# A change to a kernel

A Trainium2 kernel in Tile. Each change is traced through the code before it is run; then its result is given, and at the end why.

## The inputs

From the reference program:

~~~python
kernel_name = 'mk_gnn_resnorm_d4_gnn_r16_b4ee9a'
~~~

The reference program's inputs, by name, type and shape:

~~~text
x: float32 [6250, 128]
src: int32 [200000]
dst: int32 [200000]
edge_attr_3: float32 [200000, 3]
edge_weight1: float32 [200000, 1]
L0_gnn_t_emb: float32 [128]
L0_gnn_g1: float32 [128]
L0_gnn_bn1: float32 [128]
L0_gnn_W1: float32 [128, 128]
L0_gnn_b1: float32 [128]
L0_gnn_Wt1: float32 [128, 128]
L0_gnn_bt1: float32 [128]
L0_gnn_g2: float32 [128]
L0_gnn_bn2: float32 [128]
L0_gnn_W2: float32 [128, 128]
L0_gnn_b2: float32 [128]
L0_gnn_Wt2: float32 [128, 128]
L0_gnn_bt2: float32 [128]
L1_gnn_W: float32 [128, 128]
L1_gnn_att_src: float32 [4, 32]
L1_gnn_att_dst: float32 [4, 32]
L1_gnn_bias: float32 [128]
L2_gnn_Wq: float32 [128, 128]
L2_gnn_bq: float32 [128]
L2_gnn_Wk: float32 [128, 128]
L2_gnn_bk: float32 [128]
L2_gnn_Wv: float32 [128, 128]
L2_gnn_bv: float32 [128]
L2_gnn_We1: float32 [128, 1]
L2_gnn_be1: float32 [128]
L2_gnn_We2: float32 [8, 128]
L2_gnn_be2: float32 [8]
L2_gnn_Wo: float32 [128, 128]
L2_gnn_bo: float32 [128]
L2_gnn_ln_g: float32 [128]
L2_gnn_ln_b: float32 [128]
L3_gnn_W_msg: float32 [256, 128]
L3_gnn_b_msg: float32 [128]
L3_gnn_W_upd: float32 [256, 128]
L3_gnn_b_upd: float32 [128]
~~~

## The kernel

This version passes the check below. Parts that the changes do not touch are left out, as marked.

~~~python
import math
from contextlib import ExitStack
import concourse.bass as bass
import concourse.tile as tile
from concourse import mybir
from concourse._compat import with_exitstack
from concourse.masks import make_identity
F32 = mybir.dt.float32
I32 = mybir.dt.int32
BF16 = mybir.dt.bfloat16
AF = mybir.ActivationFunctionType
# ... lines 12 to 17 stand in the diff
P = 128
N = 6250
E = 200000
C = 128
NB = 49
NL = N - (NB - 1) * P
NK = NB + 1
T = 1568
TL = E - (P - 1) * T
G = 4
GE = G * P
NG = (P * T + NK * (GE - 1)) // GE
NC = NG * G
# ... lines 31 to 43 stand in the diff
    def pool(self, stack, name, bufs=1, space=None):
        kw = {} if space is None else {"space": space}
        return stack.enter_context(self.tc.tile_pool(name=name, bufs=bufs, **kw))
    def row(self, pool, ap, n, name):
        t = pool.tile([P, n], F32, name=name)
        self.nc.sync.dma_start(t, bass.AP(tensor=ap.tensor, offset=ap.offset, ap=[[0, P], [1, n]]))
        return t
    def col(self, pool, ap, name):
        t = pool.tile([P, 1], F32, name=name)
        self.nc.sync.dma_start(t, bass.AP(tensor=ap.tensor, offset=ap.offset, ap=[[1, P], [1, 1]]))
# ... lines 54 to 58 left out
    def weight_t(self, pool, ap, name):
        nc, n = self.nc, ap.shape[0]
        t = pool.tile([P, n], F32, name=name)
        with self.tc.tile_pool(name="wt", bufs=1) as sb, self.tc.tile_pool(name="wtp", bufs=1, space=PSUM) as ps:
# ... lines 63 to 70 left out
    def edges(self, cols, g, u):
        return cols[:, bass.ds((g + u) * G, G)]
    def block(self, table, g, u, engines=(DVE,)):
        return self.nc.values_load(
            table[0:1, bass.ds(g + u, 1)],
            engines=list(engines),
            min_val=0,
            max_val=NK - 1,
            skip_runtime_bounds_check_because="it is clamped where it is made",
# ... lines 80 to 82 left out
        st = pool.tile([P, G], I32, name=name + "_idx")
# ... lines 84 to 114 left out
        st = pool.tile([P, NB, 6], F32, name="ln_st")
# ... lines 116 to 151 left out
    def constants(self):
        nc = self.nc
        c = self.const = self.pool(self.ctx, "const")
        self.ident = c.tile([P, P], F32, name="ident")
        make_identity(nc, self.ident)
        self.iota = c.tile([P, P], F32, name="iota")
        nc.gpsimd.iota(self.iota, pattern=[[1, P]], base=0, channel_multiplier=0, allow_small_or_imprecise_dtypes=True)
        self.ones = c.tile([P, P], F32, name="ones")
        nc.vector.memset(self.ones, 1.0)
# ... lines 161 to 179 stand in the diff
        nc.gpsimd.iota(low, pattern=[[0, 1]], base=0, channel_multiplier=1)
        nc.vector.tensor_single_scalar(low, low, 15, op=ALU.bitwise_and)
        nc.vector.tensor_scalar(self.spare, low, -1.0, float(NONE - LAST), op0=ALU.mult, op1=ALU.add)
        self.any = c.tile([P, 1], F32, name="any")
        nc.vector.tensor_scalar_add(self.any, self.node, -float(LAST))
        odd = c.tile([P, 1], I32, name="odd")
        nc.gpsimd.iota(odd, pattern=[[0, 1]], base=0, channel_multiplier=1)
        nc.vector.tensor_single_scalar(odd, odd, 1, op=ALU.bitwise_and)
        self.sign = c.tile([P, 1], F32, name="sign")
        nc.vector.tensor_scalar(self.sign, odd, -2.0, 1.0, op0=ALU.mult, op1=ALU.add)
    def pcol(self):
        t = self.const.tile([P, 1], F32, name="pcol")
        self.nc.gpsimd.iota(t, pattern=[[0, 1]], base=0, channel_multiplier=1, allow_small_or_imprecise_dtypes=True)
        return t
    def given(self, pool, ap, pad, dtype, name):
        nc = self.nc
        t = pool.tile([P, T], dtype, name=name)
        nc.vector.memset(t, pad)
# ... lines 198 to 205 stand in the diff
            pool, mpool, pa, pb = with_
            n = a.shape[1] * a.shape[2] if len(a.shape) == 3 else a.shape[1]
            def like(pool, name):
                t = pool.tile([P, n], F32, name=name)
# ... lines 210 to 212 left out
            nc.scalar.copy(t, pa)
        nc.vector.tensor_tensor(out=lo, in0=a, in1=b, op=ALU.min)
        nc.vector.tensor_tensor(out=hi, in0=a, in1=b, op=ALU.max)
        if with_ is not None:
            nc.vector.copy_predicated(pa, m.bitcast(I32), pb)
            nc.vector.copy_predicated(pb, m.bitcast(I32), t)
# ... lines 219 to 229 stand in the diff
                d[:, :], d, 13, None, op0=ALU.logical_shift_left
            )
# ... lines 232 to 287 stand in the diff
            if load is not None:
                cl = sb.tile([P, M], F32, name="cl")
                wk = self.pool(st, "swk", 2)
                early = st.enter_context(ExitStack())
                mk = self.pool(early, "smk", 2, PSUM)
            def step(f, g, cols, d, l, mirror=False):
# ... lines 294 to 296 left out
                if load is not None:
                    w = [wk, mk, *self.pairs(l[:, cols], d)]
# ... lines 299 to 303 left out
            def turned(f, l, hf):
                out = []
                for a, name in ((f, "turn"), (l, "turn_l")):
                    if a is None:
                        continue
                    p = psa.tile([P, HM], F32, name=name)
                    for q in range(HB):
                        nc.tensor.transpose(
                            p[:, q * P : (q + 1) * P], a[:, hf * HM + q * P : hf * HM + (q + 1) * P], self.ident
                        )
# ... lines 314 to 324 stand in the diff
            psa = self.pool(st, "spa", 2, PSUM)
            for k in range(12, 19):
                j = k - 12
                d = 1 << j
                for hf, cols in enumerate(halves):
                    ps = turned(cur, load, hf)
                    p = ps[0]
                    o = tmp.tile([P, HM // 2], F32, name="other")
                    w = None
                    if load is not None:
                        nc.scalar.copy(cl[:, cols], ps[1])
                    if k < 18:
                        pv = p.rearrange("p (m e s d) -> p m e s d", e=2, s=2, d=d)
                        ov = o.rearrange("p (m e d) -> p m e d", e=2, d=d)
                        to = ca[:, cols].rearrange("p (m e s d) -> p m e s d", e=2, s=2, d=d)
# ... lines 340 to 373 left out
                ends = []
                for hf, cols in enumerate(halves):
# ... lines 376 to 383 left out
                    nc.scalar.copy(ov, b)
                    if load is not None:
                        nc.scalar.copy(load[:, cols], ps[1])
                    ends.append((a, ov))
                for hf, cols in enumerate(halves):
                    a, ov = ends[hf]
                    w = None if load is None else (wk, mk, *self.pairs(load[:, cols], 64))
                    self.swap(a, ov, *self.pairs(nxt[:, cols], 64), w)
                    u, v = nxt, cur
                    for q in range(5, -1, -1):
# ... lines 394 to 400 stand in the diff
        b = pool.tile([P, M], BF16, name="pl_b")
        nc.vector.tensor_single_scalar(d, k, LAST, op=ALU.bitwise_and)
        nc.vector.tensor_scalar(v, d, float(LAST), -200.0, op0=ALU.is_equal, op1=ALU.mult)
# ... lines 404 to 472 stand in the diff
        key = sc.tile([P, P * QB], F32, name="key")
        with ExitStack() as st:
            sb = self.pool(st, "so")
            zero = sb.tile([P, NB * P], F32, name="zero")
# ... lines 477 to 492 stand in the diff
                nc.gpsimd.iota(
                    pos, pattern=[[1, M]], base=0, channel_multiplier=M, allow_small_or_imprecise_dtypes=True
                )
                run = sb.tile([P, M], F32, name="run")
                cnt = sb.tile([P, M], F32, name="cnt")
                nc.vector.tensor_mul(cnt, ne[:, :M], pos)
                nc.vector.tensor_tensor_scan(run, cnt, cnt, 0.0, op0=ALU.max, op1=ALU.max)
                ps = self.pool(s2, "srp", 1, PSUM)
                pr = ps.tile([1, P], F32, name="pr")
                nc.tensor.transpose(pr, run[:, M - 1 : M], self.ident)
# ... lines 503 to 513 left out
                pt = self.pool(s2, "srt", 3, PSUM)
                keyv = key.rearrange("p (r q) -> p q r", q=QB)
                numv = num.rearrange("p (r q) -> p q r", q=QB)
                for q in range(0, QB, 4):
                    for a, to, eng in ((kx[:, 1:], keyv, "v"), (cnt, numv, "a")):
                        p = pt.tile([P, 4, P], F32, name="to_c2")
                        for k in range(4):
                            nc.tensor.transpose(p[:, k, :], a[:, (q + k) * P : (q + k + 1) * P], self.ident)
                        if eng == "v":
                            nc.vector.tensor_copy(to[:, q : q + 4, :], p)
                        else:
                            nc.scalar.activation(to[:, q : q + 4, :], p, AF.Copy, scale=-1.0)
# ... lines 526 to 543 stand in the diff
                    )
                    t2 = sb.tile([P, n], I32, name="t2")
# ... lines 546 to 560 stand in the diff
                        d = nc.gpsimd.indirect_dma_start(
                            out=cells,
                            out_offset=bass.IndirectOffsetOnAxis(ap=adr[:, q : q + 1], axis=0),
                            in_=num[:, q : q + 1],
                            in_offset=None,
# ... lines 566 to 606 stand in the diff
            ps = self.pool(st, "dgp", 1, PSUM)
            mk = self.pool(st, "dgm", 6)
            d = self.given(sb, i["dst"], PADKEY, I32, "dg_d")
            b = sb.tile([P, T], BF16, name="dg_b")
            l = sb.tile([P, T], F32, name="dg_l")
            t = sb.tile([P, T], I32, name="dg_t")
            nc.vector.tensor_single_scalar(t, d, 7, op=ALU.logical_shift_right)
            nc.vector.tensor_copy(b, t)
            nc.vector.tensor_single_scalar(t, d, P - 1, op=ALU.bitwise_and)
            nc.vector.tensor_copy(l, t)
            it = sb.tile([P, P], BF16, name="dg_i")
            nc.vector.tensor_copy(it, self.iota)
            W = T // 8
            p = ps.tile([P, NB], F32, name="dg_ps")
            for q in range(0, T, W):
                m = sb.tile([P, NB, W], BF16, name="dg_m", bufs=2)
                for k in range(NB):
                    nc.vector.tensor_scalar(m[:, k, :], b[:, q : q + W], float(k), None, op0=ALU.is_equal)
                for k in range(W):
                    oh = mk.tile([P, P], BF16, name="dg_oh")
# ... lines 627 to 633 stand in the diff
            sb = self.pool(st, "mm", 2)
            ps = self.pool(st, "mmp", 4, PSUM)
            for b in range(NB + len(stages)):
                if b < NB:
# ... lines 638 to 652 left out
        st = pool.tile([P, 6], F32, name="nm_st")
# ... lines 654 to 666 left out
        held = {}
# ... lines 668 to 677 left out
    def layer0(self, x, deg, front):
        nc, i = self.nc, self.i
        with ExitStack() as st:
# ... lines 681 to 705 left out
            with self.tc.tile_pool(name="l0n", bufs=1) as ln:
                self.layernorm(ln, x, h, gain1, bn1)
            self.dense(h, [(w1, lambda b, p: nc.vector.tensor_scalar_mul(hw[:, b, :], p, dinv[:, b : b + 1]))])
            tmp = self.pool(st, "l0t", 3)
            ps = self.pool(st, "l0q", 2, PSUM)
            def first(b, p):
# ... lines 712 to 716 left out
            def second(b, p):
# ... lines 718 to 731 left out
    def layer1_front(self, pool):
# ... lines 733 to 737 left out
        def begin(st):
            cs = self.pool(st, "l1c")
            w = self.weight(cs, i["L1_gnn_W"], "w")
            both = cs.tile([P, 2, C], F32, name="both")
# ... lines 742 to 751 left out
            tmp = cs.tile([P, 2, C], F32, name="l1_tmp")
# ... lines 753 to 770 left out
        return begin
    def layer1(self, x, deg, edges):
        nc, i = self.nc, self.i
        H, D = 4, 34
# ... lines 775 to 781 stand in the diff
            acc = sb.tile([P, NK, H * D], F32, name="acc")
            av = acc[:, :NB, :].rearrange("p b (h d) -> p b h d", d=D)
            nc.gpsimd.memset(acc, 0.0)
            acc_f = acc.rearrange("p b f -> p (b f)")
            tab_f = tab.rearrange("p b k h -> p (b k h)")
            with ExitStack() as s2:
                cs = self.pool(s2, "l1k")
                hsel = cs.tile([BH, H], F32, name="hsel")
                nc.gpsimd.iota(
                    hsel, pattern=[[1, H]], base=BH, channel_multiplier=-1, allow_small_or_imprecise_dtypes=True
                )
                hi = cs.tile([BH, H], I32, name="hi")
# ... lines 794 to 797 left out
                nc.gpsimd.iota(
                    gsel, pattern=[[-H, BG]], base=0, channel_multiplier=1, allow_small_or_imprecise_dtypes=True
# ... lines 800 to 804 left out
                with self.tc.tile_pool(name="l1s", bufs=1, space=PSUM) as ps:
# ... lines 806 to 819 left out
                def fetch(t):
# ... lines 821 to 823 left out
                    for u in range(BG):
# ... lines 825 to 838 left out
                        blk = self.block(table, g, 0)
# ... lines 840 to 844 left out
                    to = bp.tile([P, BC, 2 * H], F32, name="to")
# ... lines 846 to 851 left out
                def greatest(t, got, to):
                    nonlocal run
                    g0 = t * BG
                    fl = bp.tile([BH, GE + 1], F32, name="fl")
# ... lines 856 to 865 left out
                    sc = bp.tile([P, G, BG, H], F32, name="sc")
# ... lines 867 to 928 left out
                def sums(t, got, wt, fo):
                    for u in range(BG):
# ... lines 931 to 941 left out
                        sc = wk.tile([P, H], F32, name="scale")
                        nc.vector.tensor_scalar_add(sc, p[:, H * D :], 1.0)
                        blk = self.block(table, g, 0)
# ... lines 945 to 948 left out
                NT = NG // BG
                cur = fetch(0)
                for t in range(NT):
                    got, to = cur
                    top, old = greatest(t, got, to)
                    wt, fo = weights(t, got, to, top, old)
                    if t + 1 < NT:
                        cur = fetch(t + 1)
                    sums(t, got, wt, fo)
            with ExitStack() as s2:
                cs = self.pool(s2, "l1e")
                bias = self.row(cs, i["L1_gnn_bias"], C, "bias")
# ... lines 961 to 971 left out
                for b in range(NB):
                    hv = h[:, b, :].rearrange("p (h d) -> p h d", h=H)
                    shape = [P, H, F]
                    nc.vector.tensor_mul(
                        hv,
                        hr[:, b, :].rearrange("p (h d) -> p h d", d=D)[:, :, :F],
                        own[:, b, :].unsqueeze(2).to_broadcast(shape),
                    )
                    nc.vector.tensor_add(hv, hv, av[:, b, :, :F])
                    nc.vector.tensor_mul(hv, hv, r[:, b, :].unsqueeze(2).to_broadcast(shape))
                nc.vector.tensor_add(h, h, bias[:, None, :].to_broadcast([P, NB, C]))
# ... lines 983 to 985 left out
    def layer2(self, x, edges):
        nc, i = self.nc, self.i
        H, D = 8, C // 8
        W = H * (D + 1)
# ... lines 990 to 996 stand in the diff
            rows = dram.tile([NB * P, R], F32, name="kv_rows")
            NT = NG // BG
            w1 = self.col(sb, i["L2_gnn_We1"], "w1")
# ... lines 1000 to 1017 left out
            begin = sb.tile([NT, 2], I32, name="begin")
# ... lines 1019 to 1062 left out
            def load(g0):
# ... lines 1064 to 1109 left out
                pb = pb1.tile([P, GE], F32, name="pb")
# ... lines 1111 to 1193 left out
            bf = wk.tile([NT, 2], F32, name="bf")
# ... lines 1195 to 1211 left out
            pr = pb1.tile([P, GE], F32, name="pb")
# ... lines 1213 to 1223 left out
        with self.tc.tile_pool(name="cut", bufs=1) as sb:
# ... lines 1225 to 1239 left out
    def layer2_end(self, x, acc, scale, H, D):
        nc, i = self.nc, self.i
        shape = [P, NB, C]
        with ExitStack() as s2:
# ... lines 1244 to 1262 left out
            def add(b, p):
# ... lines 1264 to 1266 left out
            with self.tc.tile_pool(name="l2n", bufs=1) as ln:
# ... lines 1268 to 1270 left out
    def layer3(self, x, deg):
        nc, i = self.nc, self.i
        with ExitStack() as st:
# ... lines 1274 to 1278 left out
            both = sb.tile([P, 2 * C], F32, name="w_both")
# ... lines 1280 to 1292 left out
            tmp = self.pool(st, "l3t", 3)
            ps = self.pool(st, "l3q", 2, PSUM)
            full = {}
            def end(b, p):
                v = full[b] = tmp.tile([P, C], F32, name="full", bufs=4)
# ... lines 1298 to 1307 left out
            self.product(y, end, self.projection(tmp, ps, x, both, take))
    def run(self, layers=4):
        nc, i = self.nc, self.i
        x = self.const.tile([P, NB, C], F32, name="x")
        nc.vector.memset(x[:, NB - 1, :], 0.0)
        full = (NB - 1) * P
        nc.sync.dma_start(x[:, : NB - 1, :], i["x"][:full, :].rearrange("(b p) f -> p b f", p=P))
        nc.sync.dma_start(x[:NL, NB - 1, :], i["x"][full:, :])
        self.rows = self.pool(self.ctx, "rows", 1, DRAM).tile([NB * P, C], F32, name="rows")
        oc = self.pool(self.ctx, "out")
        dram = self.pool(self.ctx, "edges", 1, DRAM)
        with ExitStack() as held:
# ... lines 1320 to 1328 stand in the diff
                self.layer1(x, deg, into)
        if layers > 2:
            self.layer2(x, outof)
        if layers > 3:
            self.layer3(x, deg)
# ... lines 1334 to 1358 left out
~~~

## The check

Each version is built for the chip and then run in the instruction-level simulator with its race detector on. The run must end, and the outputs must be finite and agree with the reference within bounds. A version can fail by a data race, a semaphore race, a deadlock, NaN or inf, wrong values, a read of memory that it has not written, or a refusal by the build. The simulator fills memory that was never written with NaN and refuses most reads of bytes that still belong to an earlier tile. Tile gives a tile its slot at its first write; tiles of one tag take their slots in the order in which the code first writes them, while other ready work may be reordered; a deadlock over slots is found when the kernel is built. The race detector takes semaphore waits and drains, with what follows from them, as order. Queue order serves between TensorE's matmuls and transposes, except in the row-tile case below; on another engine it does not order a compute instruction's write after an earlier compute instruction's read, whatever the distance. It also counts as data races, when nothing orders them, two engines on one PSUM bank and 32-partition quadrant, reads included; two matmuls from different row tiles of one tiling mode into one bank and quadrant; and two Pool instructions in which different Q7 cores both read or both write the same 16 partitions, the cores being counted from each operand's start partition. A wait on an engine's compute instruction covers its earlier compute instructions. Most reads of SBUF or PSUM bytes last written under another tensor's name are refused, padding included.

## Change 1, to the kernel above

~~~diff
--- before.py
+++ after.py
@@ -12,6 +12,7 @@
 ALU = mybir.AluOpType
 AX = mybir.AxisListType
 DVE = mybir.EngineType.DVE
+SP = mybir.EngineType.SP
 ACT = mybir.EngineType.Activation
 PSUM = bass.MemoryType.PSUM
 DRAM = bass.MemoryType.DRAM
@@ -31,13 +32,14 @@
 U = 9
 M = 2048
 QB = M // P
+NS = (E + P - 1) // P
 KEYBIT = 0x40000000
 LAST = 8191
 NONE = NB * P - 1
 PADKEY = NB * P + P - 1
 PADLOC = -73.0
 BIG = 1e30
-assert NL + 16 <= P and NG % U == 0 and T + NB * G <= M and NC <= P * QB
+assert NL + 16 <= P and NG % U == 0 and NC <= P * QB and T <= M
 class Gnn:
     def __init__(self, ctx, tc, ins, out):
         self.ctx, self.tc, self.nc, self.i, self.out = ctx, tc, tc.nc, ins, out
@@ -161,19 +163,20 @@
         self.before = c.tile([P, P], F32, name="before")
         self.node = self.pcol()
         nc.vector.tensor_scalar(self.before, self.iota, self.node, None, op0=ALU.is_gt)
-        self.place = c.tile([P, NB, G], F32, name="place")
-        nc.gpsimd.iota(
-            self.place, pattern=[[0, NB], [P, G]], base=0, channel_multiplier=1, allow_small_or_imprecise_dtypes=True
-        )
-        self.fill = c.tile([P, NB, G], I32, name="fill")
-        nc.gpsimd.iota(self.fill, pattern=[[1, NB], [0, G]], base=0, channel_multiplier=0)
+        self.begins = c.tile([P, NB], F32, name="begins")
+        nc.gpsimd.iota(self.begins.bitcast(I32), pattern=[[1, NB]], base=0, channel_multiplier=0)
         nc.vector.tensor_scalar(
-            self.fill,
-            self.fill,
+            self.begins.bitcast(I32),
+            self.begins.bitcast(I32),
             20,
-            KEYBIT | (P - 1) << 13 | LAST,
+            KEYBIT | (1 << 20) - 1,
             op0=ALU.logical_shift_left,
             op1=ALU.bitwise_or,
+        )
+        nc.vector.tensor_scalar_mul(self.begins, self.begins, -1.0)
+        self.groups4 = c.tile([P, 4 * P], F32, name="groups4")
+        nc.gpsimd.iota(
+            self.groups4, pattern=[[1, 4 * P]], base=0, channel_multiplier=0, allow_small_or_imprecise_dtypes=True
         )
         self.spare = c.tile([P, 1], F32, name="spare")
         low = c.tile([P, 1], I32, name="low4")
@@ -198,8 +201,6 @@
         nc.sync.dma_start(t[: P - 1, :], ap[: (P - 1) * T].rearrange("(p t) -> p t", t=T))
         nc.sync.dma_start(t[P - 1 : P, :TL], ap[(P - 1) * T :].rearrange("(p t) -> p t", p=1))
         return t
-    def groups(self):
-        return self.tc.For_i(0, NG, U)
     def swap(self, a, b, lo, hi, with_=None):
         nc = self.nc
         if with_ is not None:
@@ -219,11 +220,11 @@
     def pairs(self, ap, d):
         v = ap.rearrange("p (m two d) -> p m two d", two=2, d=d)
         return v[:, :, 0, :], v[:, :, 1, :]
-    def keys(self, sb, ps, first, second, beside):
+    def keys(self, sb, first, second):
         nc, i = self.nc, self.i
         k = sb.tile([P, M], F32, name="k0")
         ki = k.bitcast(I32)
-        with self.tc.tile_pool(name="ks", bufs=1) as tmp, self.tc.tile_pool(name="km", bufs=3) as mk:
+        with self.tc.tile_pool(name="ks", bufs=1) as tmp:
             d = self.given(tmp, i[first], LAST, I32, "kd")
             s = self.given(tmp, i[second], LAST, I32, "ksrc")
             nc.vector.tensor_scalar(
@@ -232,56 +233,101 @@
             nc.vector.tensor_tensor(out=s, in0=s, in1=d, op=ALU.bitwise_or)
             nc.vector.tensor_single_scalar(ki[:, :T], s, KEYBIT, op=ALU.bitwise_or)
             nc.vector.memset(ki[:, T:], KEYBIT | LAST << 13 | LAST)
-            nc.vector.tensor_single_scalar(d, d, 20, op=ALU.logical_shift_right)
-            bf = tmp.tile([P, T], BF16, name="kb")
-            nc.vector.tensor_copy(bf, d)
-            if beside:
-                w = P
-                cs = tmp.tile([P, NB], F32, name="kcs")
-                for b in range(0, NB, 7):
-                    m = mk.tile([P, 7, T], BF16, name="kmask7", bufs=1)
-                    for q in range(7):
-                        nc.vector.tensor_scalar(m[:, q, :], bf, float(b + q), None, op0=ALU.is_equal)
-                    nc.vector.tensor_reduce(out=cs[:, b : b + 7], in_=m, axis=AX.X, op=ALU.add)
-            else:
-                one = tmp.tile([P, 1], BF16, name="kone")
-                nc.vector.memset(one, 1.0)
-                w = T // 14
-                cp = ps.tile([w, NB], F32, name="kcp")
-                for b in range(NB):
-                    m = mk.tile([P, T], BF16, name="kmask")
-                    nc.vector.tensor_scalar(m, bf, float(b), None, op0=ALU.is_equal)
-                    for q in range(14):
-                        nc.tensor.matmul(
-                            cp[:, b : b + 1], m[:, q * w : (q + 1) * w], one, start=q == 0, stop=q == 13
-                        )
-                cs = tmp.tile([w, NB], F32, name="kcs")
-                nc.vector.tensor_copy(cs, cp)
-            tp = ps.tile([P, NB], F32, name="ktp")
-            nc.tensor.matmul(tp, self.ones[:w, :], cs, start=True, stop=True)
-            r = tmp.tile([P, NB], I32, name="kr")
-            nc.vector.tensor_scalar(r, tp, -1.0, float(1 << 20), op0=ALU.mult, op1=ALU.add)
-            nc.vector.tensor_single_scalar(r, r, GE - 1, op=ALU.bitwise_and)
-            rf = tmp.tile([P, NB], F32, name="krf")
-            nc.vector.tensor_copy(rf, r)
-            need = tmp.tile([P, NB, G], F32, name="kneed")
-            nc.vector.tensor_tensor(
-                out=need, in0=self.place, in1=rf.unsqueeze(2).to_broadcast([P, NB, G]), op=ALU.is_lt
+        return k
+    def counts(self, pool, k):
+        nc = self.nc
+        c = pool.tile([P, NK], F32, name="counts")
+        nc.vector.memset(c[:, 0:1], float(M))
+        with self.tc.tile_pool(name="ct", bufs=1) as tmp:
+            junk = tmp.tile([P, M], BF16, name="ct_sign")
+            for b in range(NB):
+                nc.scalar.activation(
+                    junk, k, AF.Sign, bias=self.begins[:, b : b + 1], accum_out=c[:, b + 1 : b + 2]
+                )
+        return c
+    def plan(self, pool, c, table, of):
+        nc = self.nc
+        begin = pool.tile([1, 4 * P], I32, name=of + "_begin")
+        blk = pool.tile([P, M // GE], F32, name=of + "_blk")
+        fill = pool.tile([P, M // GE], I32, name=of + "_fill")
+        with ExitStack() as st:
+            tmp = self.pool(st, "pn")
+            ps = self.pool(st, "pnp", 1, PSUM)
+            both = tmp.tile([P, NB], F32, name="pn_both")
+            nc.vector.tensor_sub(both, c[:, :NB], c[:, 1:])
+            pl = ps.tile([NB, 2], F32, name="pn_len")
+            nc.tensor.matmul(pl[:, 0:1], both, self.ones[:, 0:1], start=True, stop=True)
+            n = tmp.tile([NB, 1], I32, name="pn_n")
+            nc.vector.tensor_scalar(n, pl[:, 0:1], 0.5, float(GE - 1), op0=ALU.mult, op1=ALU.add)
+            nc.vector.tensor_single_scalar(n, n, GE.bit_length() - 1, op=ALU.logical_shift_right)
+            nf = tmp.tile([NB, 1], F32, name="pn_nf")
+            nc.vector.tensor_copy(nf, n)
+            w = tmp.tile([NB, 2], F32, name="pn_w")
+            nc.vector.memset(w[:, 0:1], 1.0)
+            ln = tmp.tile([NB, 1], F32, name="pn_ln")
+            nc.vector.tensor_scalar_mul(ln, pl[:, 0:1], 0.5)
+            nc.vector.scalar_tensor_tensor(w[:, 1:2], nf, -float(GE), ln, op0=ALU.mult, op1=ALU.add)
+            nc.tensor.matmul(pl[:, 1:2], self.before[:NB, :NB], nf, start=True, stop=False)
+            nc.tensor.matmul(pl[:, 1:2], self.ident[:NB, :NB], nf, start=False, stop=True)
+            e = tmp.tile([NB, 1], F32, name="pn_e")
+            nc.vector.tensor_copy(e, pl[:, 1:2])
+            m = tmp.tile([NB, 4 * P], F32, name="pn_m")
+            nc.vector.tensor_scalar(m, self.groups4[:NB, :], e, None, op0=ALU.is_ge)
+            pb = ps.tile([1, 4 * P], F32, name="pn_pb")
+            nc.tensor.matmul(pb, w[:, 0:1], m, start=True, stop=True)
+            nc.vector.tensor_copy(table, pb)
+            po = ps.tile([1, 4 * P], F32, name="pn_po")
+            nc.tensor.matmul(po, w[:, 1:2], m, start=True, stop=True)
+            nc.vector.scalar_tensor_tensor(
+                begin, self.groups4[0:1, :], float(GE), po, op0=ALU.mult, op1=ALU.add
             )
-            nc.vector.copy_predicated(
-                ki[:, T : T + NB * G],
-                need.rearrange("p b g -> p (b g)").bitcast(I32),
-                self.fill.rearrange("p b g -> p (b g)"),
+            pp = ps.tile([P, M // GE], F32, name="pn_pp")
+            k = M // GE
+            for q in range(k):
+                nc.tensor.matmul(pp[:, q : q + 1], m[:, q :: k], w[:, 0:1], start=True, stop=True)
+            nc.vector.tensor_copy(blk, pp)
+            nc.vector.tensor_copy(fill, pp)
+            nc.vector.tensor_scalar(
+                fill,
+                fill,
+                20,
+                KEYBIT | (P - 1) << 13 | LAST,
+                op0=ALU.logical_shift_left,
+                op1=ALU.bitwise_or,
             )
-        return k
-    def sort(self, sb, out, first, second, load=None):
+        return begin, blk, fill
+    def spread(self, begin, flat, to):
+        nc = self.nc
+        k = M // GE
+        for g in range(NG):
+            r = nc.values_load(
+                begin[0:1, g : g + 1],
+                engines=[SP],
+                min_val=0,
+                max_val=P * M - GE,
+                skip_runtime_bounds_check_because="no group begins later than if all before it were full",
+            )
+            nc.sync.dma_start(
+                to[g // k : g // k + 1, :, g % k * GE : (g % k + 1) * GE],
+                flat[:, bass.ds(r, GE)].unsqueeze(0),
+            )
+    def filled(self, k, blk, fill):
+        nc = self.nc
+        q = M // GE
+        with self.tc.tile_pool(name="fl", bufs=2) as pool:
+            for u in range(q):
+                part = k[:, u * GE : (u + 1) * GE]
+                b = pool.tile([P, GE], I32, name="fl_b")
+                off = pool.tile([P, GE], F32, name="fl_off")
+                nc.vector.tensor_scalar(b, part, 20, 63, op0=ALU.logical_shift_right, op1=ALU.bitwise_and)
+                nc.vector.tensor_scalar(off, b, blk[:, u : u + 1], None, op0=ALU.not_equal)
+                nc.vector.copy_predicated(part, off.bitcast(I32), fill[:, u : u + 1].to_broadcast([P, GE]))
+    def sort(self, sb, out, cur, load=None):
         nc = self.nc
         HM, HB = M // 2, QB // 2
         halves = [slice(hf * HM, (hf + 1) * HM) for hf in range(2)]
         with ExitStack() as st:
-            with self.tc.tile_pool(name="kps", bufs=1, space=PSUM) as ps:
-                cur = self.keys(sb, ps, first, second, load is not None)
-            nxt = sb.tile([P, M], F32, name="k1")
+            given, nxt = cur, sb.tile([P, M], F32, name="k1")
             ca = sb.tile([P, M], F32, name="ca")
             cb = sb.tile([P, M], F32, name="cb")
             tmp = self.pool(st, "stm", 2)
@@ -314,11 +360,13 @@
                     out.append(p)
                 return out
             nc.vector.tensor_scalar(nxt, cur, self.sign, None, op0=ALU.mult)
-            cur, nxt = nxt, cur
+            cur, nxt = nxt, ca
             for k in range(1, 12):
                 for q in range(k - 1, -1, -1):
                     step(cur, nxt, slice(0, M), 1 << q, load, q == k - 1)
                     cur, nxt = nxt, cur
+            assert nxt is ca
+            nxt = given
             if load is not None:
                 early.close()
                 mk = wk
@@ -394,7 +442,10 @@
                         step(u, out if k == 18 and q == 0 else v, cols, 1 << q, load)
                         u, v = v, u
                 cur, nxt = u, v
-    def places(self, pool, k, to):
+    def places(self, k, to):
+        with self.tc.tile_pool(name="pl", bufs=1) as pool:
+            self.places_in(pool, k, to)
+    def places_in(self, pool, k, to):
         nc = self.nc
         d = pool.tile([P, M], I32, name="pl_d")
         v = pool.tile([P, M], F32, name="pl_v")
@@ -404,69 +455,126 @@
         nc.vector.tensor_scalar(d, k, 13, P - 1, op0=ALU.logical_shift_right, op1=ALU.bitwise_and)
         nc.vector.tensor_add(b, v, d)
         nc.scalar.dma_start(to.rearrange("(p k) e -> p (k e)", p=P), b)
-    def group_blocks(self, pool, k, table):
-        nc = self.nc
-        tg = pool.tile([P, M // GE], I32, name="tg")
-        nc.vector.tensor_scalar(tg, k[:, :M:GE], 20, 63, op0=ALU.logical_shift_right, op1=ALU.bitwise_and)
-        nc.vector.tensor_scalar_min(tg, tg, float(NK - 1))
-        nc.scalar.dma_start(table, tg)
-    def outgoing(self, c, dram):
+    def ordered(self, ic, oc, st, dram, deg):
         nc, i = self.nc, self.i
-        table = c.tile([1, 4 * P], I32, name="out_table")
+        flat1 = dram.tile([1, P * M], F32, name="in_flat")
+        flat2 = dram.tile([2, P * M], F32, name="out_flat")
+        pp = self.pool(st, "plan")
+        table1 = ic.tile([1, 4 * P], I32, name="in_table")
+        table2 = oc.tile([1, 4 * P], I32, name="out_table")
+        cnt = self.adjacency(st, flat1, pp)
+        with ExitStack() as s2:
+            kp = self.pool(s2, "kp").tile([P, 1, M + 1], F32, name="kp")
+            nc.vector.memset(kp.bitcast(I32), KEYBIT | LAST << 13 | LAST)
+            begin1, blk1, fill1 = self.plan(pp, cnt, table1, "in")
+            self.spread(begin1, flat1, kp[:, :, 1:])
+            so = self.pool(s2, "os")
+            k = so.tile([P, M], F32, name="ok")
+            l = so.tile([P, M], F32, name="ol")
+            nc.vector.memset(l[:, :], 0.0)
+            e = i["edge_weight1"].rearrange("e o -> (e o)")
+            nc.scalar.dma_start(l[: P - 1, :T], e[: (P - 1) * T].rearrange("(p t) -> p t", t=T))
+            nc.scalar.dma_start(l[P - 1 : P, :TL], e[(P - 1) * T :].rearrange("(p t) -> p t", p=1))
+            with self.tc.tile_pool(name="og0", bufs=1) as sb:
+                k0 = self.keys(sb, "src", "dst")
+                cnt = self.counts(pp, k0)
+                self.degrees(deg)
+                begin2, blk2, fill2 = self.plan(pp, cnt, table2, "out")
+                with self.tc.tile_pool(name="ogs", bufs=1) as sb:
+                    self.sort(sb, k, k0, l)
+            nc.scalar.dma_start(flat2[0, :].rearrange("(p t) -> p t", p=P), k)
+            nc.scalar.dma_start(flat2[1, :].rearrange("(p t) -> p t", p=P), l)
+            into = self.incoming(ic, dram, kp[:, 0, :], blk1, fill1)
+            kl = self.pool(s2, "kl").tile([P, 2, M], F32, name="kl")
+            nc.vector.memset(kl.bitcast(I32), KEYBIT | LAST << 13 | LAST)
+            self.spread(begin2, flat2, kl)
+            outof = self.outgoing(oc, dram, kl, blk2, fill2)
+        return (table1, *into), (table2, *outof)
+    def by_chunk(self, ps, k, to):
+        nc = self.nc
+        v = to.rearrange("p (r q) -> p q r", q=QB)
+        for q in range(0, QB, 4):
+            p = ps.tile([P, 4, P], F32, name="bc_ps")
+            for j in range(4):
+                nc.tensor.transpose(p[:, j, :], k[:, (q + j) * P : (q + j + 1) * P], self.ident)
+            nc.scalar.copy(v[:, q : q + 4, :], p)
+    def named(self, ps, k, loc, idx, row):
+        nc = self.nc
+        with self.tc.tile_pool(name="nm", bufs=1) as pool:
+            t = pool.tile([P, P * QB], F32, name="nm_k")
+            self.by_chunk(ps, k, t)
+            s = pool.tile([P, NC], I32, name="nm_s")
+            inv = pool.tile([P, NC], F32, name="nm_inv")
+            kk = t.bitcast(I32)[:, :NC]
+            nc.vector.tensor_single_scalar(s, kk, LAST, op=ALU.bitwise_and)
+            nc.vector.tensor_scalar(inv, s, float(LAST), None, op0=ALU.is_equal)
+            nc.vector.scalar_tensor_tensor(idx, inv, row, s, op0=ALU.mult, op1=ALU.add)
+            nc.vector.tensor_scalar(s, kk, 13, P - 1, op0=ALU.logical_shift_right, op1=ALU.bitwise_and)
+            nc.vector.scalar_tensor_tensor(loc, inv, -200.0, s, op0=ALU.mult, op1=ALU.add)
+    def outgoing(self, c, dram, kl, blk, fill):
+        nc = self.nc
         loc = c.tile([P, NC], F32, name="out_loc")
         idx = c.tile([P, NC], I32, name="out_idx")
         length = c.tile([P, NC], F32, name="out_len")
         lengths = dram.tile([M * P // GE, GE], F32, name="out_lengths")
         place = dram.tile([M * P // GE, GE], BF16, name="out_place")
-        with ExitStack() as st:
-            sb = self.pool(st, "og")
-            k = sb.tile([P, M], F32, name="ok")
-            l = sb.tile([P, M], F32, name="ol")
-            nc.vector.memset(l[:, :], 0.0)
-            e = i["edge_weight1"].rearrange("e o -> (e o)")
-            nc.scalar.dma_start(l[: P - 1, :T], e[: (P - 1) * T].rearrange("(p t) -> p t", t=T))
-            nc.scalar.dma_start(l[P - 1 : P, :TL], e[(P - 1) * T :].rearrange("(p t) -> p t", p=1))
-            with self.tc.tile_pool(name="ogs", bufs=1) as so:
-                self.sort(so, k, "src", "dst", l)
-            sb = self.pool(st, "oge")
-            self.group_blocks(sb, k.bitcast(I32), table)
+        k, l = kl[:, 0, :], kl[:, 1, :]
+        with self.tc.tile_pool(name="oge", bufs=1) as sb, self.tc.tile_pool(name="ogp", bufs=2, space=PSUM) as ps:
+            self.filled(k.bitcast(I32), blk, fill)
             nc.scalar.dma_start(lengths.rearrange("(p k) e -> p (k e)", p=P), l)
-            self.places(sb, k.bitcast(I32), place)
-            ps = self.pool(st, "ogp", 2, PSUM)
-            kt = sb.tile([P, P * QB], I32, name="okt")
-            lt = sb.tile([P, P * QB], F32, name="olt")
-            keyv = kt.rearrange("p (r q) -> p q r", q=QB)
-            lenv = lt.rearrange("p (r q) -> p q r", q=QB)
+            self.places(k.bitcast(I32), place)
+            self.named(ps, k, loc, idx, self.any)
+            t = sb.tile([P, P * QB], F32, name="ot")
+            self.by_chunk(ps, l, t)
+            nc.vector.tensor_copy(length, t[:, :NC])
+        return loc, idx, length, lengths, place
+    def incoming(self, c, dram, kp, blk, fill):
+        nc = self.nc
+        loc = c.tile([P, NC], F32, name="in_loc")
+        idx = c.tile([P, NC], I32, name="in_idx")
+        first = c.tile([P, P * QB], F32, name="in_first")
+        flags = dram.tile([1 << 18], F32, name="in_flags")
+        same = dram.tile([1 << 18], F32, name="in_same")
+        place = dram.tile([M * P // GE, GE], BF16, name="in_place")
+        ends = dram.tile([2, M * P // GE], F32, name="in_ends")
+        with self.tc.tile_pool(name="ex", bufs=1) as sb, self.tc.tile_pool(name="exp", bufs=2, space=PSUM) as ps:
+            ki = kp.bitcast(I32)
+            self.filled(ki[:, 1:], blk, fill)
+            nc.vector.memset(kp[:, 0:1], 0.0)
+            nc.scalar.dma_start(kp[1:P, 0:1], kp[: P - 1, M : M + 1])
+            self.places(ki[:, 1:], place)
+            self.named(ps, kp[:, 1:], loc, idx, self.spare)
+            dk = sb.tile([P, M + 1], I32, name="dk")
+            nc.vector.tensor_single_scalar(dk, ki, 13, op=ALU.logical_shift_right)
+            new = sb.tile([P, M], F32, name="new")
+            nc.vector.tensor_tensor(out=new, in0=dk[:, 1:], in1=dk[:, :M], op=ALU.not_equal)
+            nc.vector.tensor_scalar_mul(new, new, -BIG)
+            rst = sb.tile([P, M], F32, name="rst")
+            nc.vector.memset(rst, 0.0)
+            nc.vector.memset(rst[:, ::GE], BIG)
+            cum = sb.tile([P, M], F32, name="cum")
+            nc.vector.tensor_tensor_scan(cum, rst, new, 0.0, op0=ALU.add, op1=ALU.min)
+            nc.scalar.dma_start(flags.rearrange("(p t) -> p t", p=P), new)
+            nc.scalar.dma_start(same.rearrange("(p t) -> p t", p=P), cum)
+            with nc.allow_non_contiguous_dma(reason="a thousand words, once"):
+                nc.scalar.dma_start(ends[0, :].rearrange("(p k) -> p k", p=P), cum[:, GE - 1 :: GE])
+                nc.scalar.dma_start(ends[1, :].rearrange("(p k) -> p k", p=P), new[:, ::GE])
+            low = sb.tile([P, 1], F32, name="low")
+            nc.vector.memset(low, -BIG)
+            fv = first.rearrange("p (r q) -> p q r", q=QB)
             for q in range(0, QB, 4):
-                for a, to in ((k, keyv), (l, lenv)):
-                    p = ps.tile([P, 4, P], F32, name="og_ps")
-                    for j in range(4):
-                        nc.tensor.transpose(p[:, j, :], a[:, (q + j) * P : (q + j + 1) * P], self.ident)
-                    if a is k:
-                        nc.vector.tensor_copy(to[:, q : q + 4, :], p.bitcast(I32))
-                    else:
-                        nc.scalar.copy(to[:, q : q + 4, :], p)
-            nc.scalar.copy(length, lt[:, :NC])
-            s = sb.tile([P, NC], I32, name="os")
-            inv = sb.tile([P, NC], F32, name="oinv")
-            kk = kt[:, :NC]
-            nc.vector.tensor_single_scalar(s, kk, LAST, op=ALU.bitwise_and)
-            nc.vector.tensor_scalar(inv, s, float(LAST), None, op0=ALU.is_equal)
-            nc.vector.scalar_tensor_tensor(idx, inv, self.any, s, op0=ALU.mult, op1=ALU.add)
-            nc.vector.tensor_scalar(s, kk, 13, P - 1, op0=ALU.logical_shift_right, op1=ALU.bitwise_and)
-            nc.vector.scalar_tensor_tensor(loc, inv, -200.0, s, op0=ALU.mult, op1=ALU.add)
-        return table, (loc, idx, length, lengths, place)
-    def adjacency(self, c, hold, dram):
+                p = ps.tile([P, 4, P], F32, name="ex_ps")
+                for k in range(4):
+                    nc.tensor.transpose(p[:, k, :], new[:, (q + k) * P : (q + k + 1) * P], self.ident)
+                nc.scalar.activation(fv[:, q : q + 4, :], p, AF.Identity, scale=-1.0, bias=low)
+        return loc, idx, first, flags, same, place, ends
+    def adjacency(self, hold, flat, counted):
         nc, tc = self.nc, self.tc
         self.adj = self.pool(self.ctx, "adj", 1, DRAM).tile([NB, P, 64 * P], F32, name="adj")
         cells = self.adj.rearrange("b s (k o) -> (b s k) o", o=1)
-        table = c.tile([1, 4 * P], I32, name="in_table")
-        loc = c.tile([P, NC], F32, name="in_loc")
-        idx = c.tile([P, NC], I32, name="in_idx")
-        CR = NC // QB + 1
         sc = self.pool(hold, "sc")
         num = sc.tile([P, P * QB], F32, name="num")
-        adr = sc.tile([P, NC], I32, name="adr")
+        adr = sc.tile([P, NS], I32, name="adr")
         top = ExitStack()
         sc = self.pool(top, "sk")
         kx = sc.tile([P, M + 2], F32, name="kx")
@@ -477,16 +585,17 @@
             nc.gpsimd.memset(zero, 0.0)
             with ExitStack() as s2:
                 with tc.tile_pool(name="srt", bufs=1) as so:
-                    self.sort(so, kx[:, 1 : M + 1], "dst", "src")
+                    k0 = self.keys(so, "dst", "src")
+                    cnts = self.counts(counted, k0)
+                    self.sort(so, kx[:, 1 : M + 1], k0)
                 for b in range(NB):
                     nc.sync.dma_start(self.adj[b, :, : NB * P], zero)
                 nc.vector.memset(kx[:, 0:1], 0.0)
                 nc.vector.memset(kx[:, M + 1 : M + 2], 0.0)
                 nc.scalar.dma_start(kx[1:P, 0:1], kx[: P - 1, M : M + 1])
                 nc.scalar.dma_start(kx[: P - 1, M + 1 : M + 2], kx[1:P, 1:2])
-                ki = kx.bitcast(I32)
+                nc.scalar.dma_start(flat[0, :].rearrange("(p t) -> p t", p=P), kx[:, 1 : M + 1])
                 sb = self.pool(s2, "sq")
-                self.group_blocks(sb, ki[:, 1 : M + 1], table)
                 ne = sb.tile([P, M + 1], F32, name="ne")
                 nc.vector.tensor_tensor(out=ne, in0=kx[:, 1:], in1=kx[:, : M + 1], op=ALU.not_equal)
                 pos = sb.tile([P, M], F32, name="pos")
@@ -526,18 +635,15 @@
             with ExitStack() as s2:
                 sb = self.pool(s2, "sa", 2)
                 one = self.pool(s2, "sa1")
-                hole = one.tile([P, NC], I32, name="hole")
-                nc.gpsimd.iota(hole, pattern=[[1, NC]], base=NB * P, channel_multiplier=64 * P)
+                hole = one.tile([P, NS], I32, name="hole")
+                nc.gpsimd.iota(hole, pattern=[[1, NS]], base=NB * P, channel_multiplier=64 * P)
                 kk = key.bitcast(I32)
-                for r0, r1 in ((0, 14), (14, 50), (50, CR)):
-                    c0, c1 = r0 * QB, min(NC, r1 * QB)
+                for r0, r1 in ((0, 14), (14, 50), (50, P)):
+                    c0, c1 = r0 * QB, min(NS, r1 * QB)
                     n = c1 - c0
                     k = kk[:, c0:c1]
                     s = sb.tile([P, n], I32, name="s")
                     nc.vector.tensor_single_scalar(s, k, LAST, op=ALU.bitwise_and)
-                    inv = sb.tile([P, n], F32, name="inv")
-                    nc.vector.tensor_scalar(inv, s, float(LAST), None, op0=ALU.is_equal)
-                    nc.vector.scalar_tensor_tensor(idx[:, c0:c1], inv, self.spare, s, op0=ALU.mult, op1=ALU.add)
                     t1 = sb.tile([P, n], I32, name="t1")
                     nc.vector.tensor_scalar(
                         t1, k, P - 1, 13, op0=ALU.bitwise_and, op1=ALU.logical_shift_left
@@ -546,15 +652,15 @@
                     nc.vector.tensor_scalar(
                         t2, k, 13, P - 1, op0=ALU.logical_shift_right, op1=ALU.bitwise_and
                     )
-                    nc.vector.scalar_tensor_tensor(loc[:, c0:c1], inv, -200.0, t2, op0=ALU.mult, op1=ALU.add)
                     nc.vector.scalar_tensor_tensor(
                         t1, k, 63 << 20 | 63 << 7, t1, op0=ALU.bitwise_and, op1=ALU.bitwise_or
                     )
                     a = adr[:, c0:c1]
                     nc.vector.tensor_tensor(out=a, in0=t1, in1=t2, op=ALU.bitwise_or)
                     off = sb.tile([P, n], F32, name="off")
+                    nc.vector.tensor_scalar(off, s, float(LAST), None, op0=ALU.is_equal)
                     nc.vector.scalar_tensor_tensor(
-                        off, num[:, c0:c1], 0.0, inv, op0=ALU.is_equal, op1=ALU.max
+                        off, num[:, c0:c1], 0.0, off, op0=ALU.is_equal, op1=ALU.max
                     )
                     nc.vector.copy_predicated(a, off.bitcast(I32), hole[:, c0:c1])
                     for q in range(c0, c1):
@@ -566,41 +672,10 @@
                         )
                         tc.declare_no_dep(d.ins, group="adj", reason="each pair has a place of its own")
                         tc.add_to_no_dep_group("adj", d.ins)
-        first = c.tile([P, P * QB], F32, name="in_first")
-        flags = dram.tile([1 << 18], F32, name="in_flags")
-        same = dram.tile([1 << 18], F32, name="in_same")
-        place = dram.tile([M * P // GE, GE], BF16, name="in_place")
-        ends = dram.tile([2, M * P // GE], F32, name="in_ends")
-        with tc.tile_pool(name="ex", bufs=1) as sb, tc.tile_pool(name="exp", bufs=2, space=PSUM) as ps:
-            dk = sb.tile([P, M + 1], I32, name="dk")
-            nc.vector.tensor_single_scalar(dk, ki[:, : M + 1], 13, op=ALU.logical_shift_right)
-            new = sb.tile([P, M], F32, name="new")
-            nc.vector.tensor_tensor(out=new, in0=dk[:, 1:], in1=dk[:, :M], op=ALU.not_equal)
-            nc.vector.tensor_scalar_mul(new, new, -BIG)
-            rst = sb.tile([P, M], F32, name="rst")
-            nc.vector.memset(rst, 0.0)
-            nc.vector.memset(rst[:, ::GE], BIG)
-            cum = sb.tile([P, M], F32, name="cum")
-            nc.vector.tensor_tensor_scan(cum, rst, new, 0.0, op0=ALU.add, op1=ALU.min)
-            nc.scalar.dma_start(flags.rearrange("(p t) -> p t", p=P), new)
-            nc.scalar.dma_start(same.rearrange("(p t) -> p t", p=P), cum)
-            with nc.allow_non_contiguous_dma(reason="a thousand words, once"):
-                nc.scalar.dma_start(ends[0, :].rearrange("(p k) -> p k", p=P), cum[:, GE - 1 :: GE])
-                nc.scalar.dma_start(ends[1, :].rearrange("(p k) -> p k", p=P), new[:, ::GE])
-            self.places(sb, ki[:, 1 : M + 1], place)
-            low = sb.tile([P, 1], F32, name="low")
-            nc.vector.memset(low, -BIG)
-            fv = first.rearrange("p (r q) -> p q r", q=QB)
-            for q in range(0, QB, 4):
-                p = ps.tile([P, 4, P], F32, name="ex_ps")
-                for k in range(4):
-                    nc.tensor.transpose(p[:, k, :], new[:, (q + k) * P : (q + k + 1) * P], self.ident)
-                nc.scalar.activation(fv[:, q : q + 4, :], p, AF.Identity, scale=-1.0, bias=low)
         top.close()
-        return table, (loc, idx, first, flags, same, place, ends)
-    def degrees(self):
+        return cnts
+    def degrees(self, deg):
         nc, i = self.nc, self.i
-        deg = self.const.tile([P, NK], F32, name="deg")
         nc.vector.memset(deg, 0.0)
         with ExitStack() as st:
             sb = self.pool(st, "dg")
@@ -627,7 +702,6 @@
                     nc.vector.tensor_scalar(oh, it, l[:, q + k : q + k + 1], None, op0=ALU.is_equal)
                     nc.tensor.matmul(p, oh, m[:, :, k], start=q + k == 0, stop=q + k == T - 1)
             nc.vector.tensor_copy(deg[:, :NB], p)
-        return deg
     def product(self, rows, end, stages=()):
         nc = self.nc
         with ExitStack() as st:
@@ -775,7 +849,7 @@
         F = D - 2
         BG = 9
         BC, BH = BG * G, BG * H
-        table, (loc, idx, first, flags, same, place, ends) = edges
+        table, loc, idx, first, flags, same, place, ends = edges
         with ExitStack() as st:
             sb = self.pool(st, "l1")
             rows, tab = self.gat_rows, self.gat_tab
@@ -990,7 +1064,7 @@
         R = C + W
         BG = 7
         BC = BG * G
-        table, (loc, idx, length, lengths, places) = edges
+        table, loc, idx, length, lengths, places = edges
         with ExitStack() as st:
             sb = self.pool(st, "l2")
             dram = self.pool(st, "l2d", 1, DRAM)
@@ -1320,9 +1394,8 @@
             ic = self.pool(held, "in")
             front = self.layer1_front(ic)
             with ExitStack() as st:
-                into = self.adjacency(ic, st, dram)
-                outof = self.outgoing(oc, dram)
-                deg = self.degrees()
+                deg = self.const.tile([P, NK], F32, name="deg")
+                into, outof = self.ordered(ic, oc, st, dram, deg)
                 if layers > 0:
                     self.layer0(x, deg, front)
             if layers > 1:
~~~

### Trace

1. Inventory, in diff order.
 - `SP` and `NS` = 1563 are added; the assert drops `T + NB * G <= M` and gains `T <= M`.
 - `place` and `fill` constants go; `begins` [P,49] and `groups4` [P,512] come.
 - `groups()` goes. `keys` loses its counting and padding, with its PSUM tiles.
 - New: `counts` (ACT, accumulator), `plan` (4 PSUM tiles), `spread` (441 register loads and DMAs on SP), `filled` (DVE).
 - `sort` takes `cur`, ping-pongs k1/ca, and later takes `given` back.
 - `places` gets its own pool. `ordered`, `by_chunk`, `named`, `incoming` are new or moved; `adjacency` scatters NS chunks.
 - `degrees(deg)` is moved between counting and the second sort. The edge tuples are flat.

2. Constants: NG = (200704 + 50*511)//512 = 441, NC = 1764. NS = ceil(200000/128) = 1563, below 2048. `T <= M`: 1568 fits.

3. `begins`: column b holds KEYBIT | b<<20 | 0xFFFFF, the end of block b, then negated as fp32. The immediate equals the old one, since 127<<13 | 8191 = 0xFFFFF. As positive floats the bit patterns order as integers do. Sign(k + bias) is one fused add, zero only on equality. Equality would need source 8191, and real ones stay below 6250; pads lie in block 63.

4. `counts`: column 0 is 2048, column b+1 is (above) − (below) the end of block b. Column 0 minus column 1 is twice the count of block 0; the middle ones follow; the last written column is 49 of NK = 50. All columns are written before `tensor_sub`. `junk` is bf16, but the accumulator output is fp32, and ScalarE's accumulator sums fp32 results. The bias and output operands are legal.

5. `plan`. `pl[:, 0:1]` is [49,1]. n = (sum*0.5 + 511) >> 9, with 512.bit_length()-1 = 9. `before[p,f]` is f > p, so that matmul gives the exclusive prefix and `ident` adds the block itself: e is inclusive. Does the second `start=True` in the bank of `pl` damage column 0? By the Trainium skill's PSUM page it clears bits, not data, and column 0 is not accumulated again. The two matmuls into column 1 are consecutive. The four `pp` columns are all single matmuls. Each tile is at most 2 KiB: four banks. Every matmul starts at row 0.

6. Values: table[g] = number of blocks with e <= g, so 0 to 49, inside `max_val=NK - 1`. begin[g] = g*512 + sum(len − 512n) over finished blocks. g = 0 gives 0. The first group of block b gives the sum of earlier lengths. The last, g = 440, gives at most 225280, below 261632. Conversion to int32 is exact.

7. `spread`: k = 4; g = 0 goes to row 0 columns 0:512, g = 5 to row 1 columns 512:1024, g = 440 to row 110 columns 0:512. Source `flat[:, ds].unsqueeze(0)` is [1,1,512] or [1,2,512], matching the target. Only dim 0 steps partitions. dtypes match, so HWDGE is allowed. Rows left untouched were set by memset of `kp` and `kl`. The flat arrays are fully written by [128,2048] DMAs; Tile supplies the DMA waits.
 Can 441 register loads outrun their DMAs, as `begin` may be ready before `flat`? `block` already makes similar loads per group from a table ready at once; how registers are allotted is not shown. This remains a risk, not a finding.

8. `filled`: block bits against `blk[p,q]`, where m[:, q::4] gives group 4p+q. The tail of a group that ran into the next block becomes blk<<20 | 127<<13 | LAST, the padding that the old sort placed there. Groups past the total read pads (block 63) and become block 49; their source is LAST, so loc is −200 as before, and their table value is 49, as the old clamp gave.

9. Lengths: `kl`'s memset puts about 512.0 into row 1 as a float. Does a consumer meet it? Groups 0 to 440 are all overwritten by `spread`, and `length` takes only :NC = 441*4 chunks. Reads of `lengths` are in lines left out, but the layer's loop is over NT = NG // BG = 63 batches of 7, exactly 441 groups. Inside them a tail holds another edge's real length instead of 0. It is finite, and its place is −200, which matches no local node. Pads carry l = 0 from the memset. The arithmetic itself is left out.

10. `sort`: 1+…+11 = 66 swaps, even, so `nxt is ca` holds. Cur is k1, and `given` becomes the other buffer; ca is free as scratch again. `counts` reads k0 before it is overwritten, and Tile tracks that. The inner `step` lines are partly left out.

11. `adjacency`: chunks 0 to 1562; r ranges give 0:224, 224:800, 800:1563. The last chunk is half pads, and `off` sends them to `hole`, at most 6272+1562 = 7834 < 8192, unique per partition. `off` is written before its in-place use. `num` and `key` are filled for 2048 chunks.

12. `incoming`: column 0 is zeroed, then rows 1 on receive column M of the previous row after `filled`. `new` and `cum` then come out as before. `named` maps t[x, r*16+q] = key[r, q*128+x], as before; ACT's fp32 copy keeps ordinary floats. Tags `bc_ps` and `ex_ps` take four banks.

13. Tag `counts` is used twice in a bufs=1 pool: the first tile's last reader is plan 1, written before the second `counts`. No slot cycle. Tuples have 8 and 6 names on both sides.

14. Space in `degrees`: dg about 62 KB, kp 8, k and l 16, k0 8, num and adr 14.5, in 24, out 23, const 30, plan 4.5: about 191 KB of 213 KB, plus a front that is partly unseen. During `layer0` growth is about 4.5 KB; that total cannot be formed.

15. Weighing: no fault follows from the printed lines. The riskiest new access is the dynamic read of `flat` on SP, closed by `begin <= 225280` and by tracked writes of the whole flat array. What remains is space and register use, neither shown to fail. The forecast is that it should pass.

Verdict before the run: it passes the check (chance of passing: 77 in 100).

### Result

The version passed the check. It also gave the right result on a Trainium2 chip.

## Why change 1 passed

A near version deadlocked:

~~~text
DeadlockException: Deadlock detected!
Tile pn_blk_13008 (needed by I-13047, InstTensorCopy from kernel.py::288) is waiting for a slot of tag 'pn_blk' (without tag= or offset=, a tile's tag is its name) of pool 'plan' (bufs=1); all of that tag's slots are held by pn_blk_5983.
If the tiles on a line above must be live at the same time, raise bufs= for their tag or give some of them another tag.
  line 1428, in kernel: with tile.TileContext(nc) as tc:
~~~

From that version to this one:

~~~diff
--- before.py
+++ after.py
@@ -246,9 +246,9 @@
                 )
         return c
-    def plan(self, pool, c, table):
-        nc = self.nc
-        begin = pool.tile([1, 4 * P], I32, name="pn_begin")
-        blk = pool.tile([P, M // GE], F32, name="pn_blk")
-        fill = pool.tile([P, M // GE], I32, name="pn_fill")
+    def plan(self, pool, c, table, of):
+        nc = self.nc
+        begin = pool.tile([1, 4 * P], I32, name=of + "_begin")
+        blk = pool.tile([P, M // GE], F32, name=of + "_blk")
+        fill = pool.tile([P, M // GE], I32, name=of + "_fill")
         with ExitStack() as st:
             tmp = self.pool(st, "pn")
@@ -467,5 +467,5 @@
             kp = self.pool(s2, "kp").tile([P, 1, M + 1], F32, name="kp")
             nc.vector.memset(kp.bitcast(I32), KEYBIT | LAST << 13 | LAST)
-            begin1, blk1, fill1 = self.plan(pp, cnt, table1)
+            begin1, blk1, fill1 = self.plan(pp, cnt, table1, "in")
             self.spread(begin1, flat1, kp[:, :, 1:])
             so = self.pool(s2, "os")
@@ -480,5 +480,5 @@
                 cnt = self.counts(pp, k0)
                 self.degrees(deg)
-                begin2, blk2, fill2 = self.plan(pp, cnt, table2)
+                begin2, blk2, fill2 = self.plan(pp, cnt, table2, "out")
                 with self.tc.tile_pool(name="ogs", bufs=1) as sb:
                     self.sort(sb, k, k0, l)
~~~

The fragile place is the lifetime of `blk` and `fill`. `blk1` and `fill1` come from the first `plan`, but their last readers are in `filled`, reached through `self.incoming(ic, dram, kp[:, 0, :], blk1, fill1)`. In code order that follows the second `plan` and the whole second `sort`. The second `plan` writes its own `blk` in between, into the same pool `plan` with bufs=1.

In the near version both tiles had the tag `pn_blk`. The message says that `pn_blk_13008`, needed by an InstTensorCopy (likely `nc.vector.tensor_copy(blk, pp)`), waits while `pn_blk_5983` holds the only slot. The release of that tile waits for the later `filled`. What ties `filled` back to the blocked copy is not named; likely it is space or buffers held by code after the second plan.

`name=of + "_blk"`, called with "in" and "out", gives each tile its own tag and slot. `fill` had the same overlap and gets the same cure. `begin` differs: `spread(begin1, ...)` reads it before the second `plan`. `counts` stays shared safely, since `tensor_sub` in the first `plan` is its last reader, ahead of the second `counts`.

The rule, a tile's tag being its name and bufs=1 giving one slot, comes from the message.

The trace in hindsight. The pass was reached without the deciding check. Step 13 tested slot reuse only for `counts`, correctly; `blk` and `fill`, which outlive the second `plan`, were never followed. Step 8 is false in "loc is −200 as before": padding carries local 127, so `named` gives −200 + 127 = −73, equal to `PADLOC`. Step 9 repeats it in "its place is −200"; `places_in` also gives −73. The conclusion that no local node matches stands. The result settles the doubts on registers in step 7, on the stale lengths in step 9 as far as the test's inputs go, and on space in step 14. Steps 9, 10 and 14 rested partly on left-out lines.

To carry over. When a helper that allocates from a caller's bufs=1 pool is called twice, list each returned tile's last reader; if a tile is still read after the second call's first write, and that read cannot go ahead of the write, raise `bufs=` for the tag or give one of the two tiles another tag, as by a name of its own.
